# A change to a kernel

A Trainium2 kernel in raw Bass. Each change is traced through the code before it is run; then its result is given, and at the end why.

## The inputs

From the reference program:

~~~python
kernel_name = 'mk_hybrid_d1_jaxref_r8_484a71'
~~~

The reference program's inputs, by name, type and shape:

~~~text
L0_attn_a_x: float32 [4, 256, 512]
L0_attn_a_w_attn: float32 [1536, 512]
L0_attn_a_w_proj: float32 [512, 512]
L0_attn_a_adapter_wte: float32 [10, 512]
L0_attn_a_gating: float32 [1]
L0_attn_b_in_proj_w: float32 [18560, 512]
L0_attn_b_conv_w: float32 [10240, 1, 4]
L0_attn_b_conv_b: float32 [10240]
L0_attn_b_dt_bias: float32 [128]
L0_attn_b_A_log: float32 [128]
L0_attn_b_D: float32 [128]
L0_attn_b_norm_w: float32 [8192]
L0_attn_b_out_w: float32 [512, 8192]
L0_ffn_weight: float32 [512, 512]
L0_ffn_bias: float32 [512]
L0_ffn_centroids: float32 [64, 512]
L0_ffn_assignments: int32 [512]
~~~

## The kernel

This version passes the check below. Parts that the changes do not touch are left out, as marked.

~~~python
from contextlib import ExitStack
import numpy as np
import concourse.bass as bass
from concourse import mybir
F32 = mybir.dt.float32
F32R = mybir.dt.float32r
BF16 = mybir.dt.bfloat16
I32 = mybir.dt.int32
ALU = mybir.AluOpType
ACT = mybir.ActivationFunctionType
AX = mybir.AxisListType
P = 128
B, T, C = 4, 256, 512
ROWS = B * T
NT = ROWS // P
KT = C // P
EPS = 1e-5
MASKED = -1e30
# ... lines 19 to 23 left out
NCL = 64
THRESHOLD = 0.01
TEMPERATURE = 0.1
MH, MP, MN, MG, MK = 128, 64, 128, 8, 4
PAIRS = MH // 2 // MG
NXT = MH * MP // P
GHEADS = MH // MG
BLK = 3 * P
# ... lines 32 to 46 left out
    pool.tensor_scalar(mv[:, t, 0:1], mv[:, t, 0:1], mv[:, t, 1:2], -1.0, ALU.mult, ALU.mult).then_inc(s["shift"], 1)
class Shared:
    pass
def build_layernorm(nc, sh, ctx, tag, bank0, n=NT, into=None, banks=2, xn=None):
    ln = Shared()
    ln.n = n
    ln.stats = ctx.enter_context(nc.sbuf_tensor(tag + "_stats", [P, NT, 6], F32))
    ln.mv = ctx.enter_context(nc.sbuf_tensor(tag + "_mv", [P, NT, 2], F32))
    ln.xn = xn
    if xn is None:
        ln.xn = ctx.enter_context(nc.sbuf_tensor(tag + "_xn", [P, 2, C], F32))
    ln.hi, ln.lo = into or [ctx.enter_context(nc.sbuf_tensor(tag + name, [P, KT, n * P], F32R))
                            for name in ("_xnT_hi", "_xnT_lo")]
    ln.bank0 = bank0
    ln.s = {k: sh.sem(f"{tag}_{k}") for k in ("stat", "veps", "rstd", "shift", "xn", "turned", "hi", "lo")}
    def stats_dve(dve, t):
        layernorm_stats(nc, dve, sh.x, t, ln.stats, ln.mv, ln.s, 0)
    def rstd_pool(pool, t):
        layernorm_rstd(pool, t, ln.mv, sh.mhalf, ln.s, 0)
    def normalize_act(act, t):
        act.wait_ge(ln.s["shift"], t + 1)
        at_least(act, ln.s["turned"], t - 1)
        act.activation(ln.xn[:, t % 2, :], sh.x[:, t, :], ACT.Identity, scale=ln.mv[:, t, 1:2],
                       bias=ln.mv[:, t, 0:1]).then_inc(ln.s["xn"], 1)
    def turn_pe(pe, t):
        pe.wait_ge(ln.s["xn"], t + 1)
        at_least(pe, ln.s["lo"], t + 1 - banks)
        for k in range(KT):
            last = pe.transpose(sh.ps[:, ln.bank0 + t % banks, k * P:(k + 1) * P],
                                ln.xn[:, t % 2, k * P:(k + 1) * P], sh.ident[:, :])
        last.then_inc(ln.s["turned"], 1)
    def place(t):
        return slice((t % ln.n) * P, (t % ln.n + 1) * P)
    def psum(t):
        return sh.ps[:, ln.bank0 + t % banks, :].rearrange("p (k c) -> p k c", k=KT)
    def hi_act(act, t):
        act.wait_ge(ln.s["turned"], t + 1)
        act.copy(ln.hi[:, :, place(t)], psum(t)).then_inc(ln.s["hi"], 1)
    def lo_dve(dve, t):
        dve.wait_ge(ln.s["hi"], t + 1)
        dve.tensor_tensor(ln.lo[:, :, place(t)], psum(t), ln.hi[:, :, place(t)].bitcast(F32),
                          ALU.subtract).then_inc(ln.s["lo"], 1)
    ln.stats_dve, ln.rstd_pool, ln.normalize_act = stats_dve, rstd_pool, normalize_act
    ln.turn_pe, ln.hi_act, ln.lo_dve, ln.place = turn_pe, hi_act, lo_dve, place
    return ln
def three_pass(pe, out, lhs, rhs, tiles=KT, fresh=True):
    for k in range(tiles):
        (lh, ll), (rh, rl) = lhs(k), rhs(k)
        pe.matmul(out, lh, rh, start=(fresh and k == 0), stop=False)
        pe.matmul(out, lh, rl, start=False, stop=False)
        last = pe.matmul(out, ll, rh, start=False, stop=(k == tiles - 1))
    return last
def build_attention(nc, sh, ins):
    with ExitStack() as ctx:
        def sb(name, shape, dt=F32):
            return ctx.enter_context(nc.sbuf_tensor("att_" + name, shape, dt))
        sem = lambda name: sh.sem("att_" + name)
        ps, x = sh.ps, sh.x
# ... lines 105 to 110 left out
        gate = sb("gate", [P, 1])
# ... lines 112 to 116 left out
        inner = ExitStack()
        def isb(name, shape, dt=F32):
            return inner.enter_context(nc.sbuf_tensor("att_" + name, shape, dt))
        with inner:
# ... lines 121 to 123 left out
            NRAW = 4
            wq_raw = isb("w_raw", [P, NRAW, C])
            wq_hi, wq_lo = isb("w_hi", [P, 3, KT, C], F32R), isb("w_lo", [P, 3, KT, C], F32R)
# ... lines 127 to 134 left out
            made, misc = sem("made"), sem("misc_in")
            pool_padded, dve_padded = sem("pool_padded"), sem("dve_padded")
            w_hi_done, w_lo_pool, w_lo_dve = sem("w_hi_done"), sem("w_lo_pool"), sem("w_lo_dve")
            pre_done = sem("pre_done")
            proj, roped, rope_added, v_done = sem("proj"), sem("roped"), sem("rope_added"), sem("v_done")
            turned, turn_out = sem("turned"), sem("turn_out")
# ... lines 141 to 158 left out
                def load_w(n):
                    c, k = chunks[n]
                    if n >= NRAW:
                        wait_lo(sp, n - NRAW + 1)
                    col = COLUMN[c] * C
                    sp.dma_start(wq_raw[:, n % NRAW, :], ins["w_attn_T"][k * P:(k + 1) * P, col:col + C])\
                      .then_inc(w_in[n % NRAW], 16)
# ... lines 166 to 475 left out
        w_raw = sb("wp_raw", [P, 2, C])
        w_hi, w_lo = sb("wp_hi", [P, KT, C], F32R), sb("wp_lo", [P, KT, C], F32R)
# ... lines 478 to 491 left out
        block = ctx.enter_context(nc.Block())
# ... lines 493 to 521 left out
        def _(sp):
            for k in range(KT):
                at_least(sp, wp_lo, k - 1)
                sp.dma_start(w_raw[:, k % 2, :], ins["w_proj_T"][k * P:(k + 1) * P, :]).then_inc(wp_in[k], 16)
        @block.gpsimd
        def _(pool):
            def split_w(k):
                pool.wait_ge(wp_in[k], 16)
                pool.tensor_copy(w_hi[:, k, :], w_raw[:, k % 2, :]).then_inc(wp_hi, 1)
                pool.wait_ge(wp_hi, k + 1)
                pool.tensor_tensor(w_lo[:, k, :], w_raw[:, k % 2, :], w_hi[:, k, :].bitcast(F32), ALU.subtract)\
                    .then_inc(wp_lo, 1)
# ... lines 534 to 700 left out
def ffn_parts(nc, sh, ctx, tag, m, ln, logit_banks, dense_banks):
    f = Shared()
# ... lines 703 to 709 stand in the diff
    LAST = 2 * SOFT + 2
# ... lines 711 to 714 left out
    def w_high(act, k):
        act.wait_ge(f.w_in, 16)
        act.copy(m.w_hi[:, k, :], m.w_raw[:, k, :]).then_inc(f.w_hi_done, 1)
    def w_low(engine, k):
# ... lines 719 to 733 stand in the diff
        three_pass(pe, bank, lambda k: (ln.hi[:, k, ln.place(t)], ln.lo[:, k, ln.place(t)]),
                   lambda k: (m.w_hi[:, k, :], m.w_lo[:, k, :]), fresh=False).then_inc(dense, 1)
    def turn_best(pe, h):
        pe.wait_ge(sm, SOFT * h + 6)
        pe.transpose(ps[0:NCL, ln.bank0, h * P:(h + 1) * P], m.best[:, h, :], sh.ident[:, :]).then_inc(best_T, 1)
    def spread_mask(pe):
        pe.wait_ge(sm, LAST)
        pe.matmul(ps[:, ln.bank0 + 1, :], m.chosen, sh.one_hot[:, :], start=True, stop=True).then_inc(mask_ps, 1)
    def exp_half(act, h):
        act.wait_ge(sm, SOFT * h + 2)
        act.activation(m.prob[:, half_of(h), :], m.prob[:, half_of(h), :], ACT.Exp, scale=1.0 / TEMPERATURE)\
           .then_inc(ex, 1)
    def wait_x(engine, t):
        engine.wait_ge(f.x_odd if t % 2 else f.x_even, t // 2 + 1)
    def add_part(engine, t):
        engine.wait_ge(dense_read, t + 1)
        engine.tensor_tensor(x[:, t, :], x[:, t, :], m.part[:, t % 4, :], ALU.add)\
# ... lines 751 to 757 stand in the diff
                          m.row[:, 0, rows].unsqueeze(2).broadcast_to([P, 4, NCL]), ALU.subtract).then_inc(sm, 1)
    def best_half(dve, h):
        rows, prob = half_of(h), m.prob[:, half_of(h), :]
        dve.wait_ge(ex, h + 1)
        dve.tensor_reduce(m.row[:, 1, rows], prob, AX.X, ALU.add).then_inc(sm, 1)
# ... lines 763 to 788 left out
    def rows_pool(pool):
# ... lines 790 to 814 stand in the diff
            ln.stats_dve(dve, t)
        for t in range(NT):
            if t + 3 < NT:
# ... lines 818 to 827 stand in the diff
        cluster_mask(dve)
# ... lines 829 to 832 left out
    def rows_act(act, between):
        ln.normalize_act(act, 0)
        for t in range(NT):
# ... lines 836 to 844 stand in the diff
    return f
def build_ffn(nc, sh, ins):
    with ExitStack() as ctx:
        def sb(name, shape, dt=F32):
            return ctx.enter_context(nc.sbuf_tensor("ffn1_" + name, shape, dt))
        sem = lambda name: sh.sem("ffn1_" + name)
        m = Shared()
        m.w_raw, m.w_hi, m.w_lo = sb("w_raw", [P, KT, C]), sb("w_hi", [P, KT, C], F32R), sb("w_lo", [P, KT, C], F32R)
        m.prob, m.row, m.best = sb("prob", [P, NT, NCL]), sb("row", [P, 4, NT]), sb("best", [P, 2, NCL])
        m.best_c, m.chosen = sb("best_c", [NCL, 1])[:, :], sb("chosen", [NCL, P], BF16)[:, :]
# ... lines 855 to 861 stand in the diff
        bias_in, bias_done = sem("bias_in"), sem("bias_done")
        ln = build_layernorm(nc, sh, ctx, "ffn1_ln", 6)
        f = ffn_parts(nc, sh, ctx, "ffn1", m, ln, (2, 1), (3, 4, 5, 0, 2))
# ... lines 865 to 876 stand in the diff
# ... lines 877 to 893 left out
            pool.affine_select(out=bias_low[:, :], in_=bias_low[:, :], compare_op=ALU.is_ge, fill=0.0,
                               base=-1, pattern=[[0, C]], channel_multiplier=1).then_inc(bias_done, 1)
            pool.wait_ge(bias_done, 6)
            pool.tensor_tensor(sh.bias_parts[:, :], bias[:, :], bias_low[:, :], ALU.add).then_inc(bias_done, 1)
            ln.rstd_pool(pool, 6)
            f.w_low(pool, 0)
            ln.rstd_pool(pool, 7)
# ... lines 901 to 907 stand in the diff
# ... lines 908 to 910 left out
        def _(act):
            def between(t):
                if t == 0:
                    act.wait_ge(c_in, 16)
                    act.copy(sh.c_hi[:, :, :], c_raw[:, :, :]).then_inc(c_done, 1)
                if 2 <= t < 2 + KT:
                    f.w_high(act, t - 2)
            f.rows_act(act, between)
        @block.vector
        def _(dve):
            f.rows_dve(dve, lambda t: None, lambda: None)
        @block.tensor
        def _(pe):
            def before_mask():
                pe.wait_ge(hot, 2)
            def before_logits():
                pe.wait_ge(c_done, 2)
            def before_dense():
                pe.wait_ge(bias_done, 7)
            f.rows_pe(pe, (), before_logits, before_dense, before_mask)
LEAD = 5
NEXT = [(kind, k) for k in range(1, PAIRS + 1) for kind in "xg"] + [("b", 0), ("c", 0)]
CONVS = [it for it in NEXT if it[0] != "g"]
RAW = 3
WCOLS = len(CONVS) * (MK + 1) + PAIRS
AUX = ([("out", 0, i) for i in range(2)] + [("cb", b) for b in range(B)] + [("out", 0, i) for i in (2, 3)]
# ... lines 937 to 942 stand in the diff
    order = [2 * NXT + 2 * MG, tile["b"](0, 0), tile["c"](0, 0), tile["x"](0, 0), tile["g"](0, 0)]
    for g in range(MG):
        for kind, k in NEXT:
# ... lines 946 to 949 left out
def build_mixer(nc, sh, ins, out):
    with ExitStack() as ctx:
        def sb(name, shape, dt=F32):
            return ctx.enter_context(nc.sbuf_tensor("mix_" + name, shape, dt))
        sem = lambda name: sh.sem("mix_" + name)
        ps, x = sh.ps, sh.x
        w_stream, wo_stream = ins["w_in_stream"], ins["w_out_T"]
        cum_rows = nc.dram_tensor("cum_rows", (MH, ROWS), F32, kind="Internal").ap()
        xnT_hi = sb("xnT_hi", [P, KT, ROWS], F32R)
        xnT_lo = sb("xnT_lo", [P, KT, ROWS], F32R)
        consts = sb("consts", [P, MG, WCOLS])
        lead_w = sb("lead_w", [P, 3 * (MK + 1)])
        norm_w = sb("norm_w", [P, MG, PAIRS])
        dt_rows = sb("dt_rows", [P, NT, MH])
        ncum_rows = sb("ncum_rows", [P, NT, MH])
        w_raw = sb("w_raw", [P, RAW, KT * P])
        w_split = sb("w_split", [P, 2, 2, KT, P], F32R)
# ... lines 967 to 1101 stand in the diff
        cur_norm = sb("cur_norm", [P, PAIRS])
# ... lines 1103 to 1105 left out
        spread = sb("spread", [P, 2, B, BLK])
        cb = sb("cb", [P, B, BLK])
        decay = sb("decay", [P, 2, B, BLK])
        xT = sb("xT", [P, 2, ROWS])
        x_dt = sb("x_dt", [P, NT, P])
        gated = sb("gated", [P, 2, ROWS])
        g_hi, g_lo = sb("g_hi", [P, 4, ROWS], F32R), sb("g_lo", [P, 4, ROWS], F32R)
        square = sb("square", [P, ROWS])
        squares = sb("squares", [P, ROWS])
# ... lines 1115 to 1120 left out
        spread_in = [sem(f"spread_in{a}") for a in range(2)]
        ones_made, cur_ready = sem("ones_made"), sem("cur_ready")
# ... lines 1123 to 1130 left out
        flat = lambda ap, letters: ap.rearrange(f"p {letters} -> p ({letters})")
        m = Shared()
        m.w_raw = flat(bcT[:, :, :], "a t").rearrange("p (k c) -> p k c", c=C)
        m.w_hi = flat(g_hi[:, 0:2, :], "s t").rearrange("p (k c) -> p k c", c=C)
        m.w_lo = flat(w_split[:, :, :, :, :], "h s k c").rearrange("p (k c) -> p k c", c=C)
        m.prob = flat(cb[:, :, :], "b c")[:, 0:NT * NCL].rearrange("p (t c) -> p t c", c=NCL)
# ... lines 1137 to 1146 stand in the diff
        def n_conv(g, item):
            return LEAD - 2 + len(CONVS) * g + CONVS.index(item)
# ... lines 1149 to 1177 left out
        def _(sp):
            def load_w(n, at):
                at_least(sp, w_lo_done, n - RAW)
                sp.dma_start(w_raw[:, at % RAW, :], w_stream[bass.ds(n, 1), :, :]).then_inc(w_arrived[at % RAW], 16)
# ... lines 1182 to 1185 left out
            def load_spread(g, k, a):
                head = GHEADS * g + 2 * k + a
# ... lines 1188 to 1194 stand in the diff
                    load_spread(g, 0, 0)
                    load_spread(g, 0, 1)
                w = ahead(last)
                for k in range(PAIRS):
# ... lines 1199 to 1210 left out
                    if more:
# ... lines 1212 to 1219 stand in the diff
                sp.dma_start(out[t * P:(t + 1) * P, :], x[:, t, :]).then_inc(stored, 16)
            sp.wait_ge(stored, 16 * NT)
        @block.gpsimd
        def _(pool):
            def split_w(n, at, uses):
                if not (isinstance(n, int) and n < 3):
                    pool.wait_ge(projected, 2 * (n - 2))
                pool.wait_ge(w_arrived[at % RAW], 16 * uses)
                raw = w_raw[:, at % RAW, :].rearrange("p (k c) -> p k c", c=P)
                one = ones1[:, 0:1].unsqueeze(2).broadcast_to([P, KT, P])
                pool.tensor_tensor(w_hi[:, at % 2, :, :], raw, one, ALU.mult).then_inc(w_hi_done, 1)
                pool.wait_ge(w_hi_done, n)
                pool.tensor_tensor(w_lo[:, at % 2, :, :], raw, w_hi[:, at % 2, :, :].bitcast(F32),
                                   ALU.subtract).then_inc(w_lo_done, 1)
            def raw_uses(at):
                return at // RAW + (1 if at % RAW else 0)
# ... lines 1236 to 1254 left out
            def add_square(g, k):
                if k:
                    pool.wait_ge(squared, PAIRS * g + k + 1)
                    pool.tensor_tensor(squares[:, :], squares[:, :], square[:, :], ALU.add).then_inc(summed, 1)
            def group_rstd(g, at):
                pool.wait_ge(aux_free, at)
                pool.tensor_tensor(rstd[:, :], rstd[:, :], sh.mhalf[:, 0:1].broadcast_to([P, NT]), ALU.pow)\
# ... lines 1262 to 1276 stand in the diff
                    mine = w[2 * k:2 * k + 2]
# ... lines 1278 to 1282 left out
                        add_square(g - 1, PAIRS - 1)
# ... lines 1284 to 1297 stand in the diff
                            f.w_low(pool, j)
                    gate_pair(g, k)
                    if more:
# ... lines 1301 to 1308 stand in the diff
            add_square(MG - 1, PAIRS - 1)
# ... lines 1310 to 1314 left out
        def _(act):
# ... lines 1316 to 1368 left out
            def body(g, first, last):
# ... lines 1370 to 1403 left out
                if not last:
                    for kind, dst in (("b", bT), ("c", cT)):
                        w, bias = cur_conv((kind, 0))
                        for half in range(2):
                            tap0(n_product(g, (kind, 0)), dst, w, bias, half, bank_of((kind, 0)))
# ... lines 1409 to 1419 stand in the diff
            over_groups(act, body)
# ... lines 1421 to 1425 left out
        def _(dve):
# ... lines 1427 to 1482 left out
            def body(g, first, last):
# ... lines 1484 to 1491 left out
                for k in range(PAIRS):
# ... lines 1493 to 1518 left out
                    for half in range(2):
                        dve.wait_ge(y_done, 2 * pair + half + 1)
                        cols = slice(half * 512, (half + 1) * 512)
                        dve.scalar_tensor_tensor(out=xT[:, k % 2, cols], in0=xT[:, k % 2, cols],
                                                 scalar=cur[:, d_col:d_col + 1], in1=ps[:, 4 + half, :],
                                                 op0=ALU.mult, op1=ALU.add).then_inc(y_skip, 1)
                if not last:
                    for kind, dst in (("b", bT), ("c", cT)):
                        for half in range(2):
# ... lines 1528 to 1536 stand in the diff
                take_out(TAIL, t, t, False)
# ... lines 1538 to 1548 left out
                dve.wait_ge(x_added, t + 1)
# ... lines 1550 to 1564 stand in the diff
                               lambda k: (w_hi[:, at % 2, k, :], w_lo[:, at % 2, k, :]),
                               lambda k: (xnT_hi[:, k, cols], xnT_lo[:, k, cols])).then_inc(projected, 1)
# ... lines 1567 to 1629 left out
            def body(g, first, last):
# ... lines 1631 to 1655 left out
                if not last:
# ... lines 1657 to 1664 stand in the diff
                if t == 4:
                    sum_squares(MG - 1, TAIL + 4)
# ... lines 1667 to 1673 stand in the diff
        sh.enter = ctx.enter_context
        sh.held = []
        def sem(name):
            sh.held.append(nc.alloc_semaphore(name=name))
            return sh.held[-1]
        sh.sem = sem
        sb = lambda name, shape, dt=F32: ctx.enter_context(nc.sbuf_tensor(name, shape, dt))
        sh.ps = ctx.enter_context(nc.psum_tensor("ps", [P, 8, 512], F32))
        sh.x = sb("x", [P, NT, C])
        sh.ident, sh.ident16 = sb("ident", [P, P]), sb("ident16", [P, P], BF16)
        sh.zeros = sb("zeros", [P, P], BF16)
        sh.mask_qk = sb("mask_qk", [P, P], BF16)
        sh.mhalf = sb("minus_half", [P, 1])
        sh.x_arrived = [sh.sem(f"x_arrived{t}") for t in range(NT)]
        def end_of_phase():
            nc.clear_and_free_semaphores(sh.held)
            sh.held = []
# ... lines 1691 to 1697 stand in the diff
        end_of_phase()
# ... lines 1699 to 1704 left out
    place = lambda a: np.ascontiguousarray(a.astype(np.float32).reshape(2, P, HD).transpose(1, 0, 2))
# ... lines 1706 to 1709 left out
    bias = a["L0_attn_b_conv_b"].reshape(-1, P)
# ... lines 1711 to 1715 left out
    consts = np.zeros((MG, P, WCOLS), np.float32)
# ... lines 1717 to 1749 left out
    ins, given = {}, {}
# ... lines 1751 to 1753 left out
        ins[name] = nc.dram_tensor("in_" + name, v.shape, mybir.dt.from_np(v.dtype), kind="ExternalInput").ap()
# ... lines 1755 to 1758 left out
~~~

## The check

Each version is built for the chip and then run in the instruction-level simulator with its race detector on. The run must end, and the outputs must be finite and agree with the reference within bounds. A version can fail by a data race, a semaphore race, a deadlock, NaN or inf, wrong values, a read of memory that it has not written, or a refusal by the build. The simulator fills memory that was never written with NaN and refuses most reads of bytes that still belong to an earlier tile. The race detector takes semaphore waits and drains, with what follows from them, as order. Queue order serves between TensorE's matmuls and transposes, except in the row-tile case below; on another engine it does not order a compute instruction's write after an earlier compute instruction's read, whatever the distance. It also counts as data races, when nothing orders them, two engines on one PSUM bank and 32-partition quadrant, reads included; two matmuls from different row tiles of one tiling mode into one bank and quadrant; and two Pool instructions in which different Q7 cores both read or both write the same 16 partitions, the cores being counted from each operand's start partition. A wait on an engine's compute instruction covers its earlier compute instructions. Most reads of SBUF or PSUM bytes last written under another tensor's name are refused, padding included.

## Change 1, to the kernel above

~~~diff
--- before.py
+++ after.py
@@ -703,7 +703,8 @@
     ps, x = sh.ps, sh.x
     sem = lambda name: sh.sem(f"{tag}_{name}")
     f.w_in, f.w_hi_done, f.w_lo_done = sem("w_in"), sem("w_hi_done"), sem("w_lo_done")
-    logits, sm, ex, best_T = sem("logits"), sem("softmax"), sem("exp"), sem("best_T")
+    logits, logits_out, turned = sem("logits"), sem("logits_out"), sem("logits_turned")
+    sm, ex, best_T = sem("softmax"), sem("exp"), sem("best_T")
     mask_ps, masked = sem("mask_ps"), sem("masked")
     dense, dense_read = sem("dense"), sem("dense_read")
     f.x_even, f.x_odd = sem("x_even"), sem("x_odd")
@@ -719,15 +720,26 @@
         engine.wait_ge(f.w_hi_done, k + 1)
         engine.tensor_tensor(m.w_lo[:, k, :], m.w_raw[:, k, :], m.w_hi[:, k, :].bitcast(F32), ALU.subtract)\
               .then_inc(f.w_lo_done, 1)
-    def row_logits(pe, t):
-        pe.wait_ge(ln.s["lo"], t + 1)
-        three_pass(pe, ps[:, logit_banks[t // 4], (t % 4) * NCL:(t % 4 + 1) * NCL],
-                   lambda k: (ln.hi[:, k, ln.place(t)], ln.lo[:, k, ln.place(t)]),
-                   lambda k: (sh.c_hi[:, k, :], sh.c_lo[:, k, :])).then_inc(logits, 1)
+    def half_logits(pe, h):
+        pe.wait_ge(ln.s["lo"], 4 * h + 4)
+        cols = slice(h * 512, (h + 1) * 512)
+        three_pass(pe, ps[:, logit_banks[h], :], lambda k: (sh.c_hi[:, k, :], sh.c_lo[:, k, :]),
+                   lambda k: (ln.hi[:, k, cols], ln.lo[:, k, cols])).then_inc(logits, 1)
+    def copy_logits(act, h):
+        act.wait_ge(logits, h + 1)
+        act.copy(m.logits_T[:, h * 512:(h + 1) * 512], ps[0:NCL, logit_banks[h], :]).then_inc(logits_out, 1)
+    def turn_logits(pe, h):
+        pe.wait_ge(logits_out, h + 1)
+        for j in range(4):
+            t = 4 * h + j
+            last = pe.transpose(ps[:, logit_banks[h], j * NCL:(j + 1) * NCL], m.logits_T[:, t * P:(t + 1) * P],
+                                sh.ident[0:NCL, 0:NCL])
+        last.then_inc(turned, 1)
     def dense_rows(pe, t, before_dense):
         if t == 0:
             pe.wait_ge(f.w_lo_done, KT)
             before_dense()
+        pe.wait_ge(ln.s["lo"], t + 1)
         at_least(pe, dense_read, t - len(dense_banks) + 1)
         bank = ps[:, dense_banks[t % len(dense_banks)], :]
         pe.matmul(bank, sh.two_ones[:, :], sh.bias_parts[:, :], start=True, stop=False)
@@ -751,7 +763,7 @@
               .then_inc(f.x_odd if t % 2 else f.x_even, 1)
     def centre_half(dve, h):
         rows = half_of(h)
-        dve.wait_ge(logits, 4 * h + 4)
+        dve.wait_ge(turned, h + 1)
         dve.tensor_reduce(m.row[:, 0, rows], logits_of(h), AX.X, ALU.max).then_inc(sm, 1)
         dve.wait_ge(sm, SOFT * h + 1)
         dve.tensor_tensor(m.prob[:, rows, :], logits_of(h),
@@ -790,25 +802,34 @@
         for t in range(0, NT, 2):
             add_part(pool, t)
     def rows_pe(pe, early, before_logits, before_dense, before_mask):
+        def dense(t):
+            if t < NT:
+                dense_rows(pe, t, before_dense)
+        done = 0
         ln.turn_pe(pe, 0)
-        for t in range(NT):
-            if t + 1 < NT:
-                ln.turn_pe(pe, t + 1)
-            if t == 0:
+        for t in range(1, NT):
+            ln.turn_pe(pe, t)
+            if t == 5:
                 before_logits()
-            row_logits(pe, t)
-            if t in early:
-                dense_rows(pe, early.index(t), before_dense)
-            if t == NT - 1:
-                turn_best(pe, 0)
-        n = len(early)
-        for t in range(n, NT):
-            dense_rows(pe, t, before_dense)
-            if t == n + 1:
-                turn_best(pe, 1)
-            if t == n + 2 - (n > 2):
-                before_mask()
-                spread_mask(pe)
+                half_logits(pe, 0)
+            elif t in early:
+                dense(done)
+                done += 1
+            if t == 6:
+                turn_logits(pe, 0)
+        half_logits(pe, 1)
+        dense(done)
+        turn_logits(pe, 1)
+        turn_best(pe, 0)
+        dense(done + 1)
+        dense(done + 2)
+        turn_best(pe, 1)
+        if done < 2:
+            dense(done + 3)
+        before_mask()
+        spread_mask(pe)
+        for t in range(done + 3 + (done < 2), NT):
+            dense(t)
     def rows_dve(dve, row_of_x, before_mask):
         for t in range(3):
             row_of_x(t)
@@ -818,10 +839,8 @@
                 row_of_x(t + 3)
                 ln.stats_dve(dve, t + 3)
             ln.lo_dve(dve, t)
-            if t == 5:
-                centre_half(dve, 0)
-            if t == 6:
-                best_half(dve, 0)
+        centre_half(dve, 0)
+        best_half(dve, 0)
         centre_half(dve, 1)
         best_half(dve, 1)
         before_mask()
@@ -836,9 +855,11 @@
             if t + 1 < NT:
                 ln.normalize_act(act, t + 1)
             ln.hi_act(act, t)
+            between(t)
             if t == 6:
-                exp_half(act, 0)
-            between(t)
+                copy_logits(act, 0)
+        exp_half(act, 0)
+        copy_logits(act, 1)
         exp_half(act, 1)
     f.w_high, f.w_low, f.wait_x = w_high, w_low, wait_x
     f.rows_pool, f.rows_pe, f.rows_dve, f.rows_act = rows_pool, rows_pe, rows_dve, rows_act
@@ -855,7 +876,8 @@
         m.mask, m.part = sb("mask", [P, C])[:, :], sb("part", [P, 4, C])
         bias, bias_low = sb("bias", [2, C]), sb("bias_low", [2, C])
         bias_high, two_ones = sb("bias_high", [2, C], F32R), sb("two_ones", [2, P])
-        c_raw = sb("c_raw", [P, KT, NCL])
+        c_raw = sb("c_raw", [P, KT, P])
+        m.logits_T = sb("logits_T", [NCL, ROWS])
         assigned, assigned_f = sb("assigned", [NCL, C], I32), sb("assigned_f", [NCL, C])
         cluster_id = sb("cluster_id", [NCL, 1])
         c_in, misc, made, c_done, hot = sem("c_in"), sem("misc_in"), sem("made"), sem("c_done"), sem("hot")
@@ -865,12 +887,14 @@
         block = ctx.enter_context(nc.Block())
         @block.sync
         def _(sp):
-            sp.dma_start(c_raw[:, :, :], ins["centroids_T"]).then_inc(c_in, 16)
+            sp.wait_ge(made, 1)
+            sp.dma_start(c_raw[:, :, 0:NCL], ins["centroids_T"]).then_inc(c_in, 16)
             sp.dma_start(bias[:, :], ins["ffn_bias"].partition_broadcast(2)).then_inc(bias_in, 16)
             sp.dma_start(m.w_raw[:, :, :], ins["w_ffn_T"].rearrange("(k p) n -> p k n", p=P)).then_inc(f.w_in, 16)
             sp.dma_start(assigned[:, :], ins["assignments"].partition_broadcast(NCL)).then_inc(misc, 16)
         @block.gpsimd
         def _(pool):
+            pool.memset(c_raw[:, :, :], 0.0).then_inc(made, 1)
             pool.iota(cluster_id[:, :], pattern=[[0, 1]], base=0, channel_multiplier=1,
                       allow_small_or_imprecise_dtypes=True).then_inc(made, 1)
             pool.memset(two_ones[:, :], 1.0).then_inc(bias_done, 1)
@@ -901,7 +925,7 @@
             for k in range(1, KT):
                 f.w_low(pool, k)
             pool.wait_ge(misc, 16)
-            pool.wait_ge(made, 1)
+            pool.wait_ge(made, 2)
             pool.tensor_copy(assigned_f[:, :], assigned[:, :]).then_inc(hot, 1)
             pool.wait_ge(hot, 1)
             pool.tensor_scalar(sh.one_hot[:, :], assigned_f[:, :], cluster_id[:, 0:1], None, ALU.is_equal)\
@@ -937,6 +961,10 @@
        + [("x", 0, h) for h in range(2)] + [("var", h) for h in range(2)]
        + [(kind, k, i) for k in range(1, PAIRS) for kind, n in (("out", 4), ("x", 2)) for i in range(n)])
 AUX_FIRST = [use for use in AUX if use[0] != "var" and (use[0] != "out" or use[1] > 1)]
+SOFTPLUS = ((0.5087390542030334, 0.44998228549957275, 0.29751530289649963),
+            (0.4228949546813965, -0.9652982354164124, 0.06819929927587509),
+            (0.46979019045829773, -0.6826319694519043, 0.5340136289596558),
+            (0.5707834959030151, -0.10904345661401749, 0.9881095290184021))
 def stream_order():
     tile = {"g": lambda g, k: g * PAIRS + k, "x": lambda g, k: NXT + g * PAIRS + k,
             "b": lambda g, k: 2 * NXT + g, "c": lambda g, k: 2 * NXT + MG + g}
@@ -967,135 +995,6 @@
         w_hi, w_lo = w_split[:, 0], w_split[:, 1]
         w_arrived, projected = [sem(f"w_arrived{n}") for n in range(RAW)], sem("projected")
         w_hi_done, w_lo_done = sem("w_hi_done"), sem("w_lo_done")
-        def lead_split(pool, n):
-            if n == 3:
-                pool.wait_ge(projected, 2)
-            pool.wait_ge(w_arrived[n % RAW], 16)
-            raw = w_raw[:, n % RAW, :].rearrange("p (k c) -> p k c", c=P)
-            pool.tensor_copy(w_hi[:, n % 2, :, :], raw).then_inc(w_hi_done, 1)
-            pool.wait_ge(w_hi_done, n)
-            pool.tensor_tensor(w_lo[:, n % 2, :, :], raw, w_hi[:, n % 2, :, :].bitcast(F32), ALU.subtract)\
-                .then_inc(w_lo_done, 1)
-        with ExitStack() as inner:
-            def isb(name, shape, dt=F32):
-                return inner.enter_context(nc.sbuf_tensor("mdt_" + name, shape, dt))
-            ln = build_layernorm(nc, sh, inner, "mln", 6, into=(xnT_hi, xnT_lo))
-            wd_raw, wd_hi, wd_lo = isb("dt_raw", [P, KT, P]), isb("dt_hi", [P, KT, P], F32R), isb("dt_lo", [P, KT, P], F32R)
-            head = isb("head", [MH, 3])
-            z, e, s1, w2, pl = (isb(n, [MH, ROWS]) for n in ("z", "e", "s1", "w2", "poly"))
-            dt, da, cum, ones = (isb(n, [MH, ROWS]) for n in ("dt", "da", "cum", "ones"))
-            made, w_in, c_in, w_done = sem("dt_made"), sem("dt_w_in"), sem("dt_c_in"), sem("dt_w_done")
-            proj, step, ex, moved = sem("dt_proj"), sem("dt_step"), sem("dt_exp"), sem("dt_moved")
-            turned = sem("dt_turned")
-            STEPS = 17
-            block = inner.enter_context(nc.Block())
-            @block.sync
-            def _(sp):
-                sp.dma_start(wd_raw[:, :, :].rearrange("p k c -> p (k c)"), w_stream[0, :, :]).then_inc(w_in, 16)
-                sp.dma_start(head[:, 0:1], ins["dt_bias"].unsqueeze(1)).then_inc(c_in, 16)
-                sp.dma_start(head[:, 1:2], ins["A_log"].unsqueeze(1)).then_inc(c_in, 16)
-                sp.dma_start(consts[:, :, :], ins["consts"]).then_inc(c_in, 16)
-                sp.dma_start(lead_w[:, :], ins["lead_w"]).then_inc(c_in, 16)
-                sp.dma_start(norm_w[:, :, :], ins["norm_w"]).then_inc(c_in, 16)
-                for n in range(1, RAW + 1):
-                    sp.dma_start(w_raw[:, n % RAW, :], w_stream[n, :, :]).then_inc(w_arrived[n % RAW], 16)
-                sp.wait_ge(c_in, 5 * 16)
-                sp.wait_ge(step, STEPS)
-                sp.dma_start(cum_rows, cum[:, :]).then_inc(moved, 16)
-                sp.wait_ge(moved, 16)
-            @block.gpsimd
-            def _(pool):
-                for t in range(4):
-                    ln.rstd_pool(pool, t)
-                pool.wait_ge(w_done, 1)
-                pool.tensor_tensor(wd_lo[:, :, :], wd_raw[:, :, :], wd_hi[:, :, :].bitcast(F32), ALU.subtract)\
-                    .then_inc(w_done, 1)
-                for t in range(4, NT):
-                    ln.rstd_pool(pool, t)
-                pool.memset(ones[:, :], 1.0).then_inc(made, 1)
-                for n in (1, 2, 3):
-                    lead_split(pool, n)
-            @block.scalar
-            def _(act):
-                ln.normalize_act(act, 0)
-                for t in range(NT):
-                    if t + 1 < NT:
-                        ln.normalize_act(act, t + 1)
-                    ln.hi_act(act, t)
-                    if t == 1:
-                        act.wait_ge(w_in, 16)
-                        act.copy(wd_hi[:, :, :], wd_raw[:, :, :]).then_inc(w_done, 1)
-                act.wait_ge(c_in, 5 * 16)
-                act.activation(head[:, 2:3], head[:, 1:2], ACT.Exp).then_inc(ex, 1)
-                for half in range(2):
-                    cols = slice(half * 512, (half + 1) * 512)
-                    act.wait_ge(proj, half + 1)
-                    act.activation(e[:, cols], ps[:, half, :], ACT.Abs, bias=head[:, 0:1]).then_inc(ex, 1)
-                    act.activation(z[:, cols], ps[:, half, :], ACT.Relu, bias=head[:, 0:1]).then_inc(ex, 1)
-                act.wait_ge(ex, 5)
-                act.activation(e[:, :], e[:, :], ACT.Exp, scale=-1.0).then_inc(ex, 1)
-            @block.vector
-            def _(dve):
-                for t in range(3):
-                    ln.stats_dve(dve, t)
-                for t in range(NT):
-                    if t + 3 < NT:
-                        ln.stats_dve(dve, t + 3)
-                    ln.lo_dve(dve, t)
-                nstep = [0]
-                def chained(instruction):
-                    nstep[0] += 1
-                    instruction.then_inc(step, 1)
-                    dve.wait_ge(step, nstep[0])
-                dve.wait_ge(ex, 6)
-                chained(dve.tensor_scalar(s1[:, :], e[:, :], 2.0, None, ALU.add))
-                chained(dve.reciprocal(s1[:, :], s1[:, :]))
-                chained(dve.tensor_tensor(s1[:, :], s1[:, :], e[:, :], ALU.mult))
-                chained(dve.tensor_tensor(w2[:, :], s1[:, :], s1[:, :], ALU.mult))
-                chained(dve.tensor_scalar(pl[:, :], w2[:, :], 1.0 / 13.0, None, ALU.mult))
-                for n in (11, 9, 7, 5, 3):
-                    chained(dve.scalar_tensor_tensor(out=pl[:, :], in0=pl[:, :], scalar=1.0 / n, in1=w2[:, :],
-                                                     op0=ALU.add, op1=ALU.mult))
-                chained(dve.scalar_tensor_tensor(out=pl[:, :], in0=pl[:, :], scalar=1.0, in1=s1[:, :], op0=ALU.add,
-                                                 op1=ALU.mult))
-                chained(dve.scalar_tensor_tensor(out=dt[:, :], in0=pl[:, :], scalar=2.0, in1=z[:, :], op0=ALU.mult,
-                                                 op1=ALU.add))
-                chained(dve.tensor_scalar(da[:, :], dt[:, :], head[:, 2:3], -1.0, ALU.mult, ALU.mult))
-                dve.wait_ge(made, 1)
-                for b in range(B):
-                    tb = slice(b * T, (b + 1) * T)
-                    chained(dve.tensor_tensor_scan(cum[:, tb], ones[:, tb], da[:, tb], 0.0, ALU.mult, ALU.add))
-                for n in range(4):
-                    dve.wait_ge(turned, n + 1)
-                    dst, scale = ((dt_rows, 1.0), (ncum_rows, -1.0))[n // 2]
-                    dve.tensor_scalar(dst[:, 4 * (n % 2):4 * (n % 2) + 4, :],
-                                      ps[:, 4 + n, :].rearrange("p (t h) -> p t h", h=MH), scale, None, ALU.mult)
-            @block.tensor
-            def _(pe):
-                for t in range(NT):
-                    ln.turn_pe(pe, t)
-                pe.wait_ge(w_done, 2)
-                for half in range(2):
-                    pe.wait_ge(ln.s["lo"], 4 * half + 4)
-                    cols = slice(half * 512, (half + 1) * 512)
-                    three_pass(pe, ps[:, half, :], lambda k: (wd_hi[:, k, :], wd_lo[:, k, :]),
-                               lambda k: (xnT_hi[:, k, cols], xnT_lo[:, k, cols])).then_inc(proj, 1)
-                pe.wait_ge(ex, 5)
-                for n in (1, 2):
-                    pe.wait_ge(w_lo_done, n)
-                    for half in range(2):
-                        cols = slice(half * 512, (half + 1) * 512)
-                        three_pass(pe, ps[:, 2 * n - 2 + half, :],
-                                   lambda k: (w_hi[:, n % 2, k, :], w_lo[:, n % 2, k, :]),
-                                   lambda k: (xnT_hi[:, k, cols], xnT_lo[:, k, cols])).then_inc(projected, 1)
-                for n in range(4):
-                    pe.wait_ge(step, STEPS)
-                    src = (dt, cum)[n // 2]
-                    for j in range(4):
-                        t = 4 * (n % 2) + j
-                        last = pe.transpose(ps[:, 4 + n, j * P:(j + 1) * P], src[:, t * P:(t + 1) * P],
-                                            sh.ident[:, :])
-                    last.then_inc(turned, 1)
         wo_raw = sb("wo_raw", [P, 2, C])
         wo_hi, wo_lo = sb("wo_hi", [P, 4, C], F32R), sb("wo_lo", [P, 4, C], F32R)
         cur = sb("cur", [P, WCOLS])
@@ -1137,10 +1036,28 @@
         m.row, m.best = sb("ffn_row", [P, 4, NT]), sb("ffn_best", [P, 2, NCL])
         m.best_c, m.chosen = sb("ffn_best_c", [NCL, 1])[:, :], sb("ffn_chosen", [NCL, P], BF16)[:, :]
         m.mask = xT[:, 0, 0:C]
+        m.logits_T = xT[0:NCL, 1, :]
         m.part = flat(gated[:, :, :], "s t").rearrange("p (s c) -> p s c", c=C)
         ln = build_layernorm(nc, sh, ctx, "ffn2_ln", 0, into=(xnT_hi, xnT_lo),
                              xn=square[:, :].rearrange("p (s c) -> p s c", c=C))
         f = ffn_parts(nc, sh, ctx, "ffn2", m, ln, (2, 3), (4, 5, 6, 7, 2))
+        flat = lambda ap, letters: ap.rearrange(f"p {letters} -> p ({letters})")
+        wide = lambda ap, letters, n: flat(ap, letters)[:, n * ROWS:(n + 1) * ROWS]
+        mln = build_layernorm(nc, sh, ctx, "mln", 6, into=(xnT_hi, xnT_lo),
+                              xn=square[:, :].rearrange("p (s c) -> p s c", c=C))
+        dt_raw = x_dt[:, 0:KT, :]
+        dt_hi = g_hi[:, 0, 0:KT * P].rearrange("p (k c) -> p k c", c=P)
+        dt_lo = g_lo[:, 0, 0:KT * P].rearrange("p (k c) -> p k c", c=P)
+        head, shifts = sb("head", [MH, 3]), sb("shifts", [MH, 4])
+        z, e, poly, dt = (wide(u[:, :, :], "t c", n) for n in range(4))
+        e2, factor, da = (wide(decay[:, :, :, :], "a b c", n) for n in range(3))
+        cum, ones = squares, wide(spread[:, :, :, :], "a b c", 0)
+        dt_in, c_in, dt_split = sem("dt_in"), sem("c_in"), sem("dt_split")
+        shifts_made, rate_done, dt_proj = sem("shifts_made"), sem("rate_done"), sem("dt_proj")
+        dt_abs, dt_exp, dt_factor, dt_sum = sem("dt_abs"), sem("dt_exp"), sem("dt_factor"), sem("dt_sum")
+        dt_step, cum_stored, dt_turned, dt_out = sem("dt_step"), sem("cum_stored"), sem("dt_turned"), sem("dt_out")
+        DT_READY, CUM_READY = 5, 8
+        DT_BANKS = (6, 7, 4, 5)
         block = ctx.enter_context(nc.Block())
         def n_product(g, item):
             return LEAD + len(NEXT) * g + NEXT.index(item)
@@ -1188,7 +1105,6 @@
                 at_least(sp, exped, head - 1)
                 row = cum_rows[bass.ds(head, 1), :].broadcast_to([P, ROWS]).rearrange("p (b t) -> p b t", t=T)
                 sp.dma_start(spread[:, a, :, 0:T], row).then_inc(spread_in[a], 16)
-                sp.dma_start(spread[:, a, :, T:BLK], row[:, :, P:T]).then_inc(spread_in[a], 16)
             def body(g, first, last):
                 if first:
                     load_wo(g, 0)
@@ -1212,8 +1128,24 @@
                         load_spread(g, k + 1, 1)
                 for dg, j in w[2 * PAIRS:]:
                     load_w(LEAD + len(NEXT) * (g + dg) + j, LEAD + j)
-            for n in range(RAW + 1, LEAD + 2):
-                load_w(n, n)
+            def store_cum(half):
+                cols = slice(half * 512, (half + 1) * 512)
+                sp.wait_ge(dt_step, CUM_READY * (half + 1))
+                sp.dma_start(cum_rows[:, cols], cum[:, cols]).then_inc(cum_stored, 16)
+            sp.dma_start(flat(dt_raw, "k c"), w_stream[0, :, :]).then_inc(dt_in, 16)
+            sp.dma_start(head[:, 0:1], ins["dt_bias"].unsqueeze(1)).then_inc(c_in, 16)
+            sp.dma_start(head[:, 1:2], ins["A_log"].unsqueeze(1)).then_inc(c_in, 16)
+            sp.dma_start(lead_w[:, :], ins["lead_w"]).then_inc(c_in, 16)
+            for n in range(1, RAW + 1):
+                sp.dma_start(w_raw[:, n % RAW, :], w_stream[n, :, :]).then_inc(w_arrived[n % RAW], 16)
+            sp.dma_start(consts[:, :, :], ins["consts"]).then_inc(c_in, 16)
+            sp.dma_start(norm_w[:, :, :], ins["norm_w"]).then_inc(c_in, 16)
+            load_w(RAW + 1, RAW + 1)
+            load_w(RAW + 2, RAW + 2)
+            store_cum(0)
+            load_w(RAW + 3, RAW + 3)
+            store_cum(1)
+            sp.wait_ge(cum_stored, 32)
             over_groups(sp, body)
             for t in range(NT):
                 f.wait_x(sp, t)
@@ -1262,15 +1194,15 @@
                     .then_inc(rstd_done, 1)
             def causal(g, k, a):
                 for b in range(B):
-                    diag = spread[:, a, b, :].rearrange("p (i c) -> p i c", c=P)[:, 0::2, :]
-                    last = pool.affine_select(out=diag, in_=diag, compare_op=ALU.is_ge, fill=MASKED, base=0,
-                                              pattern=[[0, 2], [1, P]], channel_multiplier=-1)
+                    blocks = spread[:, a, b, :].rearrange("p (i c) -> p i c", c=P)
+                    last = pool.affine_select(out=blocks[:, 0::2, :], in_=blocks[:, 0:2, :], compare_op=ALU.is_ge,
+                                              fill=MASKED, base=0, pattern=[[0, 2], [1, P]], channel_multiplier=-1)
                 last.then_inc(selected, 1)
             def body(g, first, last):
                 w = ahead(last)
                 if first:
                     for a in range(2):
-                        pool.wait_ge(spread_in[a], 32)
+                        pool.wait_ge(spread_in[a], 16)
                         causal(g, 0, a)
                 for k in range(PAIRS):
                     more = not (last and k == PAIRS - 1)
@@ -1284,14 +1216,14 @@
                     if k == 1 and not first:
                         group_rstd(g - 1, n_aux(g, ("var", 1)) + 1)
                     if more:
-                        pool.wait_ge(spread_in[0], 32 * (PAIRS * g + k + 2))
+                        pool.wait_ge(spread_in[0], 16 * (PAIRS * g + k + 2))
                     wo_low(g, k)
                     if more:
                         causal(g, k + 1, 0)
                     for dg, j in mine[1:]:
                         split_ahead(g, dg, j)
                     if more:
-                        pool.wait_ge(spread_in[1], 32 * (PAIRS * g + k + 2))
+                        pool.wait_ge(spread_in[1], 16 * (PAIRS * g + k + 2))
                     else:
                         pool.wait_ge(projected, 2 * (N_PRODUCTS - 1))
                         for j in range(KT):
@@ -1301,8 +1233,27 @@
                         causal(g, k + 1, 1)
                 for dg, j in w[2 * PAIRS:]:
                     split_ahead(g, dg, j)
+            def add_linear(half):
+                cols = slice(half * 512, (half + 1) * 512)
+                pool.wait_ge(dt_exp, half + 1)
+                pool.tensor_tensor(z[:, cols], z[:, cols], e[:, cols], ALU.add).then_inc(dt_sum, 1)
             pool.memset(ones1[:, :], 1.0).then_inc(ones_made, 1)
-            pool.wait_ge(ones_made, 1)
+            for n, (_, shift, _) in enumerate(SOFTPLUS):
+                pool.memset(shifts[:, n:n + 1], shift).then_inc(shifts_made, 1)
+            pool.memset(ones[:, 0:T], 1.0).then_inc(ones_made, 1)
+            for t in range(3):
+                mln.rstd_pool(pool, t)
+            pool.wait_ge(dt_split, 1)
+            pool.tensor_tensor(dt_lo, dt_raw, dt_hi.bitcast(F32), ALU.subtract).then_inc(dt_split, 1)
+            mln.rstd_pool(pool, 3)
+            pool.wait_ge(ones_made, 2)
+            split_w(1, 1, raw_uses(1))
+            for t in range(4, NT):
+                mln.rstd_pool(pool, t)
+            split_w(2, 2, raw_uses(2))
+            add_linear(0)
+            split_w(3, 3, raw_uses(3))
+            add_linear(1)
             for n in range(4, LEAD + 2):
                 split_w(n, n, raw_uses(n))
             over_groups(pool, body)
@@ -1409,11 +1360,52 @@
                     for kind, dst in (("b", bT), ("c", cT)):
                         silu_conv(n_conv(g, (kind, 0)), dst[:, :])
                     load_exp()
-            act.wait_ge(ones_made, 1)
+            def dt_exponential(half):
+                cols = slice(half * 512, (half + 1) * 512)
+                act.wait_ge(dt_proj, half + 1)
+                act.activation(e[:, cols], ps[:, 4 + half, :], ACT.Abs, bias=head[:, 0:1]).then_inc(dt_abs, 1)
+                act.activation(z[:, cols], ps[:, 4 + half, :], ACT.Relu, bias=head[:, 0:1]).then_inc(dt_abs, 1)
+                act.wait_ge(dt_abs, 2 * half + 2)
+                act.activation(e[:, cols], e[:, cols], ACT.Exp, scale=-1.0).then_inc(dt_exp, 1)
+                act.wait_ge(dt_exp, half + 1)
+                act.activation(e2[:, cols], e[:, cols], ACT.Square).then_inc(dt_factor, 1)
+            def dt_factors(half):
+                cols = slice(half * 512, (half + 1) * 512)
+                for n, (scale, _, _) in enumerate(SOFTPLUS):
+                    used = 4 * half + n
+                    if used >= 2:
+                        act.wait_ge(dt_step, CUM_READY * ((used - 2) // 4) + (used - 2) % 4 + 1)
+                    act.activation(factor[:, (n % 2) * 512:(n % 2 + 1) * 512], e[:, cols], ACT.Square, scale=scale,
+                                   bias=shifts[:, n:n + 1]).then_inc(dt_factor, 1)
+            def dt_to_rows(n):
+                half, which = n // 2, n % 2
+                act.wait_ge(dt_turned, n + 1)
+                dst, scale = ((dt_rows, 1.0), (ncum_rows, -1.0))[which]
+                act.activation(dst[:, 4 * half:4 * half + 4, :],
+                               ps[:, DT_BANKS[n], :].rearrange("p (t h) -> p t h", h=MH), ACT.Identity,
+                               scale=scale).then_inc(dt_out, 1)
+            mln.normalize_act(act, 0)
+            act.wait_ge(dt_in, 16)
+            act.copy(dt_hi, dt_raw).then_inc(dt_split, 1)
+            for t in range(NT):
+                if t + 1 < NT:
+                    mln.normalize_act(act, t + 1)
+                if t == 7:
+                    dt_exponential(0)
+                mln.hi_act(act, t)
+                if t == 2:
+                    act.wait_ge(c_in, 5 * 16)
+                    act.activation(head[:, 2:3], head[:, 1:2], ACT.Exp).then_inc(rate_done, 1)
+            act.wait_ge(shifts_made, 4)
+            dt_factors(0)
+            dt_exponential(1)
+            dt_factors(1)
             for n, dst in ((1, bT), (2, cT), (3, xT[:, 0, :])):
                 for half in range(2):
                     tap0(n, dst, lead_w[:, (n - 1) * MK + MK - 1:(n - 1) * MK + MK],
                          lead_w[:, 3 * MK + n - 1:3 * MK + n], half, 2 if n == 2 else 0)
+            for n in range(4):
+                dt_to_rows(n)
             for n, dst in ((1, bT[:, :]), (2, cT[:, :]), (3, xT[:, 0, :])):
                 silu_conv(n - 1, dst)
             silu_gate(4, gated[:, 0, :])
@@ -1528,9 +1520,42 @@
                             conv_taps(n_conv(g, (kind, 0)), dst, cur_w((kind, 0)), half, bank_of((kind, 0)))
                         if kind == "b":
                             scale_x(n_aux(g, ("x", PAIRS - 1, 0)), GHEADS * g + GHEADS)
+            def dt_and_sums(half):
+                cols = slice(half * 512, (half + 1) * 512)
+                base, done = CUM_READY * half, 5 * half
+                dve.wait_ge(dt_factor, done + 1)
+                for n, (_, _, rest) in enumerate(SOFTPLUS):
+                    dve.wait_ge(dt_factor, done + n + 2)
+                    if n:
+                        dve.wait_ge(dt_step, base + n)
+                    dve.scalar_tensor_tensor(out=poly[:, cols], in0=factor[:, (n % 2) * 512:(n % 2 + 1) * 512],
+                                             scalar=rest, in1=poly[:, cols] if n else e2[:, cols],
+                                             op0=ALU.add, op1=ALU.mult).then_inc(dt_step, 1)
+                dve.wait_ge(dt_step, base + 4)
+                dve.wait_ge(dt_sum, half + 1)
+                dve.scalar_tensor_tensor(out=dt[:, cols], in0=poly[:, cols], scalar=-1.0, in1=z[:, cols],
+                                         op0=ALU.mult, op1=ALU.add).then_inc(dt_step, 1)
+                dve.wait_ge(dt_step, base + DT_READY)
+                dve.wait_ge(rate_done, 1)
+                dve.tensor_scalar(da[:, cols], dt[:, cols], head[:, 2:3], -1.0, ALU.mult, ALU.mult).then_inc(dt_step, 1)
+                dve.wait_ge(dt_step, base + 6)
+                dve.wait_ge(ones_made, 2)
+                for b in (2 * half, 2 * half + 1):
+                    tb = slice(b * T, (b + 1) * T)
+                    dve.tensor_tensor_scan(cum[:, tb], ones[:, 0:T], da[:, tb], 0.0, ALU.mult, ALU.add)\
+                       .then_inc(dt_step, 1)
+            for t in range(3):
+                mln.stats_dve(dve, t)
+            for t in range(NT):
+                if t + 3 < NT:
+                    mln.stats_dve(dve, t + 3)
+                mln.lo_dve(dve, t)
+            for half in range(2):
+                dt_and_sums(half)
             for n, dst in ((1, bT), (2, cT), (3, xT[:, 0, :])):
                 for half in range(2):
                     conv_taps(n - 1, dst, lead_w[:, (n - 1) * MK:n * MK], half, 2 if n == 2 else 0)
+            dve.wait_ge(dt_out, 4)
             scale_x(0, 0)
             over_groups(dve, body)
             for t in range(4):
@@ -1550,15 +1575,19 @@
             f.rows_dve(dve, row_of_x, lambda: None)
         @block.tensor
         def _(pe):
-            readers = [("conv", 0), ("conv", 1)]
-            def product(n, at, reader):
+            readers = [None, None]
+            def product(n, at, reader, halves=(0, 1)):
                 pe.wait_ge(w_lo_done, n)
-                kind, count = readers.pop(0)
-                readers.append(reader)
-                for half in range(2):
+                if 0 in halves:
+                    readers.append(reader)
+                before = readers[-3]
+                if 1 in halves:
+                    readers.pop(0)
+                kind, count = before or ("none", 0)
+                for half in halves:
                     if kind == "conv":
                         pe.wait_ge(convolved, 6 * count + 3 * half + 3)
-                    else:
+                    if kind == "gate":
                         pe.wait_ge(silu_g, 2 * count + half + 1)
                     cols = slice(half * 512, (half + 1) * 512)
                     three_pass(pe, ps[:, 2 * ((at + 1) % 2) + half, :],
@@ -1657,8 +1686,36 @@
                     next_product(g, ("b", 0))
                     turn_x(n_aux(g, ("x", PAIRS - 1, 0)), n_conv(g, ("x", PAIRS)), 0)
                     next_product(g, ("c", 0))
+            def dt_product(half):
+                pe.wait_ge(dt_split, 2)
+                pe.wait_ge(mln.s["lo"], 4 * half + 4)
+                cols = slice(half * 512, (half + 1) * 512)
+                three_pass(pe, ps[:, 4 + half, :], lambda k: (dt_hi[:, k, :], dt_lo[:, k, :]),
+                           lambda k: (xnT_hi[:, k, cols], xnT_lo[:, k, cols])).then_inc(dt_proj, 1)
+            def turn_dt(n):
+                half, which = n // 2, n % 2
+                pe.wait_ge(dt_step, CUM_READY * half + (DT_READY, CUM_READY)[which])
+                src = (dt, cum)[which]
+                for j in range(4):
+                    t = 4 * half + j
+                    last = pe.transpose(ps[:, DT_BANKS[n], j * P:(j + 1) * P], src[:, t * P:(t + 1) * P],
+                                        sh.ident[:, :])
+                last.then_inc(dt_turned, 1)
+            for t in range(5):
+                mln.turn_pe(pe, t)
+            dt_product(0)
+            mln.turn_pe(pe, 5)
+            mln.turn_pe(pe, 6)
+            product(1, 1, ("conv", 0), (0,))
+            mln.turn_pe(pe, 7)
+            dt_product(1)
+            product(1, 1, ("conv", 0), (1,))
+            product(2, 2, ("conv", 1))
             product(3, 3, ("conv", 2))
+            for n in range(4):
+                turn_dt(n)
             product(4, 4, ("gate", 0))
+            pe.wait_ge(dt_out, 4)
             turn_x(0, 2, 0)
             over_groups(pe, body)
             for t in range(NT):
@@ -1667,7 +1724,7 @@
                 out_rows(TAIL + t + 2 * (t // 4), PAIRS * MG, 2, t, t % 4 == 0)
             pe.wait_ge(silu_g, 2 * PAIRS * MG)
             pe.wait_ge(y_skip, 2 * PAIRS * MG)
-            f.rows_pe(pe, (2, 4, 6), lambda: None, lambda: None, lambda: None)
+            f.rows_pe(pe, (1, 2, 3, 6), lambda: None, lambda: None, lambda: None)
 def build(nc, ins, out):
     with ExitStack() as ctx:
         sh = Shared()
@@ -1691,7 +1748,7 @@
             nc.all_engine_barrier()
         build_attention(nc, sh, ins)
         end_of_phase()
-        sh.c_hi, sh.c_lo = sb("c_hi", [P, KT, NCL], F32R), sb("c_lo", [P, KT, NCL], F32R)
+        sh.c_hi, sh.c_lo = sb("c_hi", [P, KT, P], F32R), sb("c_lo", [P, KT, P], F32R)
         sh.one_hot = sb("one_hot", [NCL, C], BF16)
         sh.bias_parts, sh.two_ones = sb("bias_parts", [2, C], F32R), sb("two_ones", [2, P], F32R)
         build_ffn(nc, sh, ins)
~~~

### Trace

1. The diff, in order.
- ffn_parts: new semaphores `logits_out` and `logits_turned`. `row_logits` becomes `half_logits`, `copy_logits` and `turn_logits`, on `logit_banks[h]` and `m.logits_T`. `dense_rows` gains a wait on `lo`. `centre_half` waits on `turned`.
- `rows_pe`, `rows_dve`, `rows_act`: new issue orders.
- build_ffn: `c_raw` padded to P columns, memset on Pool, `made` now reaches 2.
- Mixer: the dt block is removed and its work moves into the main block, with scratch in `u`, `decay`, `squares`, `spread`, `x_dt`, `g_hi`, `g_lo`. SOFTPLUS factors are new. `spread_in` counts 16 per load. `causal` writes block 2 from block 1. `product` gains `halves`.
- ffn2: `early` goes from (2, 4, 6) to (1, 2, 3, 6). build: `c_hi`/`c_lo` widened, `two_ones` unchanged.

2. Does the padded centroid tile hold unwritten bytes? Pool runs `pool.memset(c_raw[:, :, :], 0.0).then_inc(made, 1)` and SP waits `made` 1 before the DMA into columns 0:64. ACT copies all 128 columns after `c_in` 16. The later wait `made` 2 covers the iota. Closed.

3. ffn1, `early=()`, so `done` stays 0. PE turns 0..5, runs half_logits(0) into bank 2 (`lo` >= 4), turns 6, then turn_logits(0) waits `logits_out` 1. ACT issues that copy after `hi_act(6)`, whose `turned` 7 comes from turn_pe(6), issued earlier. No cycle there. half_logits(1) goes to bank 1. dense(0..3) use banks 3, 4, 5, 0, and dense(4) on bank 2 follows `spread_mask`, which waits `sm` LAST. dense(5) wants `dense_read` 1, also after the mask. ffn1 holds.

4. Mixer lead-in on PE. `readers` starts [None, None]. product(1) half 0 appends conv0 and takes readers[-3] = None; half 1 takes None again and pops. product(2) gets None. product(3) gets conv0 before it rewrites banks 0 and 1. product(4) gets conv1 for banks 2 and 3. The two-part call keeps the count right.

5. dt banks. dt_product writes banks 4 and 5, and ACT reads them under `dt_proj`. turn_dt writes banks 6, 7, 4, 5. turn_dt(0) waits `dt_step` 5, reached after all `lo_dve` on DVE, so banks 6 and 7 are free. turn_dt(2) waits 13, which follows `dt_sum` 2 and `dt_exp` 2, hence ACT's reads of banks 4 and 5. Closed.

6. Factor slots: used = 2 waits `dt_step` 1, used = 3 waits 2, used = 4 waits 8*0+2+1 = 3, used = 7 waits 8+1+1 = 10. Each names the DVE read of the slot two uses back. `dt_factor` counts 5 per half: the e2 square plus four. The DVE waits 1, 2..5, then 6, 7..10 match.

7. Can Pool and ACT hold each other? Pool's split_w(3) waits `projected` 2; PE reaches product(1) half 1 after dt_product(1), needing `lo` 8, `dt_split` 2 and split 1. add_linear(0) waits `dt_exp` 1, issued by ACT at t = 7. add_linear(1) waits `dt_exp` 2, after dt_factors(0), whose `dt_step` waits need only the first two multiplies. No cycle.

8. spread: `ones` is `spread[:, 0, 0, 0:256]`. SP waits `cum_stored` 32 before over_groups; the stores wait `dt_step` 8 and 16, which follow the scans. The DMA over `ones` is ordered. `causal` reads blocks 0 and 1 and writes 0 and 2, so block 2 is produced before use, and one 16 per load matches the removed second DMA.

9. ffn2 on PE, with `early = (1, 2, 3, 6)`, `logit_banks = (2, 3)`, `dense_banks = (4, 5, 6, 7, 2)`. t = 1: dense(0), bank 4. t = 2: dense(1), bank 5. t = 3: dense(2), bank 6. t = 5: half_logits(0), bank 2. t = 6: dense(3), bank 7, then turn_logits(0) back into bank 2. t = 7: turn_pe(7). `done` is now 4. half_logits(1) follows, bank 3, then `dense(done)` = dense(4): bank dense_banks[4] = 2.

10. Is bank 2 free at dense(4)? Its turned logits are read by `centre_half(0)` on DVE: tensor_reduce and tensor_tensor over `logits_of(0)`. dense(4) calls `at_least(pe, dense_read, 4 - 5 + 1)` = 0, no wait. Its other wait is `lo` 5. half_logits(1) waited `lo` 8, but `rows_dve` issues lo_dve(7) before `centre_half(0)`, so that increment covers nothing of the reads. The first PE wait that covers them is turn_best(0), on `sm` SOFT*0+6, issued after dense(4) and turn_logits(1). In the old order turn_best(0) stood at t = 7, before dense(4). Now the bias matmul with `start=True` writes all 512 columns of bank 2 with nothing ordering it against the DVE reads. The Trainium skill's PSUM page says engines must be guarded by bank and quadrant. This is a race on every schedule.

11. Continuing: after turn_best(0), `dense(done + 1)` = dense(5) waits `dense_read` 5-5+1 = 1. ACT's list contains no dense reader, Pool cannot read PSUM, and DVE's printed list has none before `cluster_mask`. The mask needs `chosen`, which needs turn_best(1), issued on PE after dense(6). The body of cluster_mask is left out, but spread_mask waits `sm` LAST and stands later on PE too. So PE appears to stall at dense(5) for ever. That comes after dense(4) in the same queue.

12. Two faults stand in ffn2, both from `done` = 4. The unordered write to bank 2 is reached first, since dense(4) precedes dense(5) on PE and `centre_half(0)` can proceed. A detector that reports at the access meets the bank 2 race; one that reports only at the end would show the stall instead. The forecast is a data race, with deadlock as the close alternative.

Verdict before the run: it fails with a data race (chance of passing: 4 in 100).

### Result

The version failed with a data race.

~~~text
PsumBankConflict: PSUM bank conflict (core 0): PE WRITE(ps) and the earlier DVE READ(ps) both use PSUM bank 2, partitions 0-31, and nothing orders them: the earlier instruction is DVE instruction #1689 and engine PE is only synchronized with DVE instructions through #1688.
Prior Instruction I-9129 : DVE TensorReduce wait:S[ffn2_logits_turned]>=1 out=[dt.float32@mix_ffn_row_set:[[32, 128], [1, 4]]] in=[dt.float32@ps_set+1024:[[4096, 128], [64, 4], [1, 64]]] op=AluOpType.max axis=AxisListType.X  update:S[ffn2_softmax]++1
Current Instruction I-12728 :  PE Matmult wait:S[ffn2_ln_lo]>=5 out=[dt.float32@ps_set+1024:[[4096, 128], [1, 512]]] in=[dt.float32r@bias_parts_set:[[512, 2], [1, 512]], dt.float32r@two_ones_set:[[128, 2], [1, 128]]] start_tensor_calc=True stop_tensor_calc=False tile_size=(32, 128) tile_position=(0, 0) 
~~~

## Trying a fix

Steps 10 and 11 found this: the PE Matmult waiting `ffn2_ln_lo` 5 is dense(4), unordered after DVE #1689, the TensorReduce on bank 2. Repair: `done` must be 2, putting dense(4) after turn_best(0) and dense(5) after the mask; shortening `early` cures both, leaving ffn1's order intact.

~~~diff
--- before.py
+++ after.py
@@ -1725,5 +1725,5 @@
             pe.wait_ge(silu_g, 2 * PAIRS * MG)
             pe.wait_ge(y_skip, 2 * PAIRS * MG)
-            f.rows_pe(pe, (1, 2, 3, 6), lambda: None, lambda: None, lambda: None)
+            f.rows_pe(pe, (1, 2), lambda: None, lambda: None, lambda: None)
 def build(nc, ins, out):
     with ExitStack() as ctx:
~~~

With `done` = 2, dense(2) to dense(4) stand before the mask. dense(4) follows turn_best(0), whose `sm` 6 covers both bank 2 reads of `centre_half(0)`. dense(5) follows `spread_mask`, so its wait on `dense_read` 1 can be met. dense(2) and dense(3) move later, behind `lo` 8, on banks 6 and 7. The remaining risk is a fault in the ffn2 tail or in the values, which the failing run never reached; that seems small. Chance of passing: 88 in 100.

The patched version passed the check.

The run confirms that rows 4 and 5 stand late enough in the simulator; the patched version was not run on a chip. The patch cures the race and gives up issuing rows 2 and 3 inside the loop. "`done` must be 2" is too strong: 0 or 1 also puts row 4 after `turn_best(0)` and row 5 after the mask. With 3, row 4 would also follow `turn_best(0)`; only the stall inferred in step 11, at row 5 before the mask, rules 3 out, and that inference rests on left-out lines. Reordering the tail of `rows_pe` is another place to mend.

## Why change 1 failed

The deciding rule is in the Trainium skill's PSUM page: two engines on one bank and quadrant must be ordered. Before the change, `turn_best(0)` at t = 7 stood ahead of row 4 and its `sm` wait covered the reads. A chip is exposed too: an overlap raises `PSUM_COLLISION` and spoils reads, and an early bias matmul overwrites the logits. How often the timing meets is not run.

The trace in hindsight. The forecast of a data race was right, and step 10 decided it. One sentence of step 10 is false: the first PE wait that covers the reads is not the one in `turn_best(0)` but `logits_out` 2 in `turn_logits(1)`, since ACT issues `copy_logits(1)` after `exp_half(0)`, which waits `sm` 2. Both PE waits are issued after row 4, so the forecast does not change.

Step 11's stall at row 5 was not run and rests partly on the left-out body of `cluster_mask` and the left-out dense reader. The patched version lacks that order: with `done` 2, row 5 is issued after `spread_mask`. Its passing run also settles, for the simulator, the doubts closed in steps 2 to 8, since those lines are unchanged in it.

To carry over. When a tuple or a new issue order changes which rows are issued early, recompute which row lands on a PSUM bank shared with another use, and check that a wait issued on PE no later than that row covers the other engines' earlier accesses to the same bank and quadrants.
